# Two interleaved softmax-sum chains on GpSimd, with block-0 tail work rescheduled in the last pair

A Trainium2 kernel in raw Bass, reviewed for correctness before it was run.

## The reference

~~~python
import numpy as np
import jax
import jax.numpy as jnp
def _softmax(x, axis=-1):
    return jax.nn.softmax(x, axis=axis)
def _gelu(x):
    return jax.nn.gelu(x, approximate=True)
def _silu(x):
    return jax.nn.silu(x)
def _sigmoid(x):
    return jax.nn.sigmoid(x)
def _layernorm(x, axis=-1, eps=1e-05):
    m = jnp.mean(x, axis=axis, keepdims=True)
    v = jnp.var(x, axis=axis, keepdims=True)
    return (x - m) / jnp.sqrt(v + eps)
def _scatter_add(tgt, idx, src, axis=0):
    return tgt.at[idx].add(src)
def _segment_sum(src, seg, n):
    return jax.ops.segment_sum(src, seg, n)
kernel_name = 'mk_xattn_ffn_d1_seqx_r4_ae9dfa'
def setup_inputs(seed: int=0):
    np.random.seed(seed)
    _w = jnp.asarray
    def _rec_inputs():
        import jax
        import jax.numpy as jnp
        _rk = jax.random.key(seed)
        x = -0.0002928 + 1 * jax.random.normal(jax.random.fold_in(_rk, 1), (1, 2048, 256), jnp.float32)
        _lenS = 2048 - jax.random.randint(jax.random.fold_in(_rk, 7), (1,), 0, max(1, 2048 // 4) + 1, jnp.int32)
        _lenS2 = 1601 - jax.random.randint(jax.random.fold_in(_rk, 8), (1,), 0, max(1, 1601 // 4) + 1, jnp.int32)
        _ctx_768P = jax.random.normal(jax.random.fold_in(_rk, 11), (1, 16, 192), jnp.float32)
        _ctx_768c = jax.random.dirichlet(jax.random.fold_in(_rk, 511), 0.3 * jnp.ones((16,), jnp.float32), (1, 1601))
        _ctx_768t = jnp.einsum('bsk,bkd->bsd', _ctx_768c, _ctx_768P)
        _ctx_768t = _ctx_768t * jax.lax.rsqrt(jnp.mean(jnp.square(_ctx_768t)) + 1e-12) * 0.953939
        ctx_768 = 2.09791e-05 + 1.00001 * (_ctx_768t + 0.3 * jax.random.normal(jax.random.fold_in(_rk, 611), (1, 1601, 192), jnp.float32))
        _validS = jnp.arange(2048)[None, :] < _lenS[:, None]
        _validS2 = jnp.arange(1601)[None, :] < _lenS2[:, None]
        _causal = jnp.tril(jnp.ones((2048, 2048), dtype=bool))
        mask_BxS2_bf1 = jnp.ones((1, 1601), dtype=bool)
        return (x, ctx_768, mask_BxS2_bf1)
    x, ctx_768, mask_BxS2_bf1 = _rec_inputs()
    def _L0_xattn_setup():
        import jax, jax.numpy as jnp
        import numpy as np
        import math
        B, N, M = (4, 256, 256)
        DIM, CTX_DIM = (256, 192)
        HEADS, DIM_HEAD = (16, 64)
        INNER = HEADS * DIM_HEAD
        def layer_norm(t, g, eps=1e-05):
            mean = jnp.mean(t, axis=-1, keepdims=True)
            var = jnp.mean((t - mean) ** 2, axis=-1, keepdims=True)
            return (t - mean) * jax.lax.rsqrt(var + eps) * g
        key = jax.random.key(seed)
        ks = jax.random.split(key, 8)
        return {'x': jax.random.normal(ks[0], (B, N, DIM), jnp.float32), 'context': jax.random.normal(ks[1], (B, M, CTX_DIM), jnp.float32), 'mask': jnp.ones((B, M), dtype=bool), 'g_norm': jnp.ones((DIM,), jnp.float32), 'null_kv': jax.random.normal(ks[2], (2, DIM_HEAD), jnp.float32), 'Wq': jax.random.normal(ks[3], (DIM, INNER), jnp.float32) * DIM ** (-0.5), 'Wkv': jax.random.normal(ks[4], (CTX_DIM, 2 * INNER), jnp.float32) * CTX_DIM ** (-0.5), 'Wout': jax.random.normal(ks[5], (INNER, DIM), jnp.float32) * INNER ** (-0.5), 'g_out': jnp.ones((DIM,), jnp.float32)}
    _L0_xattn_all = _L0_xattn_setup()
    _L0_xattn_in = {k: v for k, v in _L0_xattn_all.items() if k in ('g_norm', 'null_kv', 'Wq', 'Wkv', 'Wout', 'g_out')}
    del _L0_xattn_all
    def _L0_ffn_setup():
        import jax, jax.numpy as jnp
        import numpy as np
        import math
        D_IN = 256
        FEATURES = (1024, 1024, 256)
        BATCH, SEQ = (8, 512)
        def _conn_dense(kernel_bool, x):
            w = jnp.where(kernel_bool, jnp.float32(1.0), jnp.float32(-1.0))
            return x @ w
        key = jax.random.key(seed)
        kx, kk0, kk1, kk2 = jax.random.split(key, 4)
        x = jax.random.normal(kx, (BATCH, SEQ, D_IN), dtype=jnp.float32)
        k0 = jax.random.randint(kk0, (2 * D_IN, FEATURES[0]), 0, 2).astype(jnp.bool_)
        k1 = jax.random.randint(kk1, (FEATURES[0], FEATURES[1]), 0, 2).astype(jnp.bool_)
        k2 = jax.random.randint(kk2, (FEATURES[1], FEATURES[2]), 0, 2).astype(jnp.bool_)
        s0 = jnp.asarray(1.0 / math.sqrt(2 * D_IN), dtype=jnp.float32)
        s1 = jnp.asarray(1.0 / math.sqrt(FEATURES[0]), dtype=jnp.float32)
        s2 = jnp.asarray(1.0 / math.sqrt(FEATURES[1]), dtype=jnp.float32)
        return {'x': x, 'k0': k0, 'k1': k1, 'k2': k2, 's0': s0, 's1': s1, 's2': s2}
    _L0_ffn_all = _L0_ffn_setup()
    _L0_ffn_in = {k: v for k, v in _L0_ffn_all.items() if k in ('k0', 'k1', 'k2', 's0', 's1', 's2')}
    del _L0_ffn_all
    return {'x': x, 'ctx_768': ctx_768, 'mask_BxS2_bf1': mask_BxS2_bf1, 'L0_xattn_g_norm': _L0_xattn_in['g_norm'], 'L0_xattn_null_kv': _L0_xattn_in['null_kv'], 'L0_xattn_Wq': _L0_xattn_in['Wq'], 'L0_xattn_Wkv': _L0_xattn_in['Wkv'], 'L0_xattn_Wout': _L0_xattn_in['Wout'], 'L0_xattn_g_out': _L0_xattn_in['g_out'], 'L0_ffn_k0': _L0_ffn_in['k0'], 'L0_ffn_k1': _L0_ffn_in['k1'], 'L0_ffn_k2': _L0_ffn_in['k2'], 'L0_ffn_s0': _L0_ffn_in['s0'], 'L0_ffn_s1': _L0_ffn_in['s1'], 'L0_ffn_s2': _L0_ffn_in['s2']}
def reference(x, ctx_768, mask_BxS2_bf1, L0_xattn_g_norm, L0_xattn_null_kv, L0_xattn_Wq, L0_xattn_Wkv, L0_xattn_Wout, L0_xattn_g_out, L0_ffn_k0, L0_ffn_k1, L0_ffn_k2, L0_ffn_s0, L0_ffn_s1, L0_ffn_s2):
    import jax
    import jax.numpy as jnp
    def _L0_xattn_ref(x, context, mask, g_norm, null_kv, Wq, Wkv, Wout, g_out):
        import jax, jax.numpy as jnp
        import numpy as np
        import math
        B, N, M = (4, 256, 256)
        DIM, CTX_DIM = (256, 192)
        HEADS, DIM_HEAD = (16, 64)
        INNER = HEADS * DIM_HEAD
        def layer_norm(t, g, eps=1e-05):
            mean = jnp.mean(t, axis=-1, keepdims=True)
            var = jnp.mean((t - mean) ** 2, axis=-1, keepdims=True)
            return (t - mean) * jax.lax.rsqrt(var + eps) * g
        b = x.shape[0]
        scale = DIM_HEAD ** (-0.5)
        sqrt_scale = math.sqrt(scale)
        x = layer_norm(x, g_norm)
        q = x @ Wq
        kv = context @ Wkv
        k, v = jnp.split(kv, 2, axis=-1)
        def to_heads(t):
            return t.reshape(b, t.shape[1], HEADS, DIM_HEAD).transpose(0, 2, 1, 3)
        q, k, v = (to_heads(q), to_heads(k), to_heads(v))
        nk = jnp.broadcast_to(null_kv[0], (b, HEADS, 1, DIM_HEAD))
        nv = jnp.broadcast_to(null_kv[1], (b, HEADS, 1, DIM_HEAD))
        k = jnp.concatenate([nk, k], axis=2)
        v = jnp.concatenate([nv, v], axis=2)
        q = q * sqrt_scale
        k = k * sqrt_scale
        sim = jnp.einsum('bhid,bhjd->bhij', q, k)
        max_neg = -jnp.finfo(sim.dtype).max
        full_mask = jnp.pad(mask, ((0, 0), (1, 0)), constant_values=True)
        sim = jnp.where(full_mask[:, None, None, :], sim, max_neg)
        attn = jax.nn.softmax(sim.astype(jnp.float32), axis=-1).astype(sim.dtype)
        out = jnp.einsum('bhij,bhjd->bhid', attn, v)
        out = out.transpose(0, 2, 1, 3).reshape(b, -1, INNER)
        out = out @ Wout
        return layer_norm(out, g_out)
    def _L0_ffn_ref(x, k0, k1, k2, s0, s1, s2):
        import jax, jax.numpy as jnp
        import numpy as np
        import math
        D_IN = 256
        FEATURES = (1024, 1024, 256)
        BATCH, SEQ = (8, 512)
        def _conn_dense(kernel_bool, x):
            w = jnp.where(kernel_bool, jnp.float32(1.0), jnp.float32(-1.0))
            return x @ w
        h = jnp.concatenate([x, -x], axis=-1)
        h = s0 * _conn_dense(k0, h)
        h = jax.nn.relu(h) * 2
        h = s1 * _conn_dense(k1, h)
        h = jax.nn.relu(h) * 2
        h = s2 * _conn_dense(k2, h)
        return h
    x = x + _L0_xattn_ref(_layernorm(x, axis=-1), ctx_768, mask_BxS2_bf1, L0_xattn_g_norm, L0_xattn_null_kv, L0_xattn_Wq, L0_xattn_Wkv, L0_xattn_Wout, L0_xattn_g_out)
    x = x + _L0_ffn_ref(_layernorm(x, axis=-1), L0_ffn_k0, L0_ffn_k1, L0_ffn_k2, L0_ffn_s0, L0_ffn_s1, L0_ffn_s2)
    return x
_drawn_inputs = setup_inputs
def setup_inputs(seed=0):
    import zlib
    import numpy as np
    out = dict(_drawn_inputs(seed))
    spreads = {'L0_xattn_g_norm': (1.0, 0.2), 'L0_xattn_g_out': (1.0, 0.2)}
    factors = {'L0_xattn_null_kv': 8.0}
    for name, (base, spread) in spreads.items():
        noise = np.random.default_rng([zlib.crc32(name.encode()), seed]).standard_normal(out[name].shape)
        drawn = base * np.exp(spread * noise) if base else spread * noise
        out[name] = jnp.asarray(drawn.astype(out[name].dtype))
    for name, factor in factors.items():
        out[name] = (out[name] * factor).astype(out[name].dtype)
    return out
~~~

## The kernel before

This version passed the check below.

Parts that the change does not touch are left out, as marked.

~~~python
from contextlib import ExitStack
import concourse.bass as bass
from concourse import mybir
F32 = mybir.dt.float32
F32R = mybir.dt.float32r
U8 = mybir.dt.uint8
ALU = mybir.AluOpType
ACT = mybir.ActivationFunctionType
AX = mybir.AxisListType
P = 128
SEQ, DIM = 2048, 256
CTX, CDIM = 1601, 192
HEADS, HD = 16, 64
INNER = HEADS * HD
PAIRS = HEADS // 2
QT = SEQ // P
QB, QW = 4, 512
DC = DIM // P
KEYS = CTX + 1
KT = (KEYS + P - 1) // P
KPAD = KT * P
NULL_TILE, NULL_ROW = CTX // P, CTX % P
CAUG = CDIM + 2
C1 = CAUG - P
KCH = KPAD // 4
MXW = 512
MXF = KEYS // MXW
MXR = KEYS - MXF * MXW
MXJ = 4 * MXF + 1
QH = QT // 2
SW = QW // 2
FF = 1024
FK = FF // P
EPS = 1e-5
SCALE = float(HD) ** -0.5
MASKED = -30000.0
STEPS = QB * KT
CYCLES = STEPS // 2
RING = 8
S_BUFS = 2
BY_VECTOR = {QB * PAIRS - 1: (5, 6, 7, 8)}
BY_TENSOR = {b: (12,) for b in range(QB * PAIRS - QB, QB * PAIRS - 1)} | {QB * PAIRS - 1: (11, 12)}
assert STEPS % 2 == 0 and (STEPS - RING // 2) % RING == 0
assert MXF == 3 and 0 < MXR and MXR % 2 == 0 and 4 * MXR <= 512 and KPAD % 4 == 0
CT_N = (KT + 1) // 2
XT_N = QT // 2
V_BESIDE_K = [0, 2, 2, 3]
K_AT, Q_AT, MX_AT, L_AT, C_AT = (4, 5, 6, 10), (11, 14, 18, 19), (22, 3, 9, 16), (9, 15, 22, 2), (17, 18)
RECIP_AT = (11, 17, 24, 4)
HEAD_SA = 8
W1_AT = {17: (0, 1, 2), 18: (3, 4, 5), 21: (6,), 22: (7,)}
W0_AT = {18: 0, 19: 1, 21: 2, 22: 3}
ALL_BY_VECTOR = CYCLES * (PAIRS - 1) + 18
def plan_pair(first, last):
    plan = [{"pre": [], "post": [], "C": [], "spare": []} for _ in range(CYCLES)]
    stream = [(0, qb, j) for qb in range(1, QB) for j in range(MXJ)][HEAD_SA:]
    if not last:
        stream += [(1, 0, j) for j in range(MXJ)] + [(1, 1, j) for j in range(HEAD_SA)]
    x = 0
    for c in range(CYCLES):
        for where in ("pre", "post"):
            if x < len(stream):
                plan[c][where].append((x, stream[x]))
                x += 1
# ... lines 65 to 90 left out
PLAN_FIRST, X_FIRST, Y_FIRST, THIRD_FIRST = plan_pair(True, False)
PLAN, X_PAIR, Y_PAIR, THIRD_PAIR = plan_pair(False, False)
PLAN_LAST, X_LAST, Y_LAST, _ = plan_pair(False, True)
# ... lines 94 to 119 left out
            y += 1
    return out, x, y
HEAD, HEAD_X, HEAD_Y = plan_head()
def spare_bank(c):
    ended = sum(c > (KT * (qb + 1) - 1) // 2 + 1 for qb in range(QB - 1))
    return 1 - ended % 2, ended
def third_bank(c):
    return spare_bank(c)[0] if c else 0
def y_before(plan, step):
    return sum(len(plan[i]["spare"]) for i in range(step // 2 + 1))
def sums_of(b):
    return [kt for kt in range(KT) if kt not in BY_VECTOR.get(b, ()) + BY_TENSOR.get(b, ())]
def sums_until(b):
    return 1 + sum(len(sums_of(a)) - 1 for a in range(b))
def freed_by(b, kt):
    return sums_until(b) + max(sums_of(b).index(kt), 1)
def sums_job(plan, dn, qb):
    return next(y for at in plan for y, job in at["spare"] if job == ("L", dn, qb))
def seeds_until(step):
    k, odd = divmod(step, 2)
    if k < ALL_BY_VECTOR:
        return k + 1, 2 * k + 1 + odd
    return ALL_BY_VECTOR + 2 * (k - ALL_BY_VECTOR) + 1 + odd, 2 * ALL_BY_VECTOR
def plan_chain():
    roots, steps = [], []
    for k in range(8):
        if k < 4:
            roots.append(("A", k))
# ... lines 148 to 152 left out
ROOT, ORDER = plan_chain()
CHAIN_N = len(ORDER)
# ... lines 155 to 158 left out
def xattn_ffn_kernel(nc, x, ctx_in, mask, g_norm, null_kv, wq, wkv, wout, g_out, k0, k1, k2, s0, s1, s2, out):
    v_dram = nc.dram_tensor("v_scratch", [PAIRS, P, KT, P], F32, kind="Internal").ap()
    o_dram = nc.dram_tensor("o_scratch", [PAIRS, P, SEQ], F32, kind="Internal").ap()
    s_dram = nc.dram_tensor("s_scratch", [PAIRS, QB, 2, QW], F32, kind="Internal").ap()
    m_dram = nc.dram_tensor("m_scratch", [PAIRS, QB, 2, QW], F32, kind="Internal").ap()
    r_dram = nc.dram_tensor("r_scratch", [PAIRS, QB, 2, QW], F32, kind="Internal").ap()
    with ExitStack() as es:
        def psum(name, shape):
            return es.enter_context(nc.psum_tensor(name, shape, F32))
        def sem(name):
            return es.enter_context(nc.semaphore(name))
# ... lines 170 to 246 left out
        assert at["spent"] <= end_tail0, (at["spent"], end_tail0)
        xres = sb("xres", [P, QT, DIM], region="tail0")
        w0 = sb("w0", [P, DC, FF], F32R, region="tail0")
        w1 = [sb("w1_0", [P, FF], F32R, region="tail0")]
        cst = [sb(f"cst{r}", [P, 2, 6], region="tail0") for r in range(2)]
        cmv = [sb(f"cmv{r}", [P, 2, 2], region="tail0") for r in range(2)]
        cve = [sb(f"cve{r}", [P, 2], region="tail0") for r in range(2)]
        crs = [sb(f"crs{r}", [P, 2], region="tail0") for r in range(2)]
        assert at["tail0"] <= end_spent, (at["tail0"], end_spent)
        at["late"] = end_all
        attn = [sb(f"attn{r}", [P, DIM], region="spent") for r in range(2)]
        assert at["spent"] <= end_tail0, (at["spent"], end_tail0)
        w1 += [sb(f"w1_{k}", [P, FF], F32R, region="late") for k in range(1, FK)]
        otb = sb("otb", [P, PAIRS, QW], region="late")
        acc_d = sb("acc_d", [P, 2, QW], region="sum")
        fT = [sb(f"fT{m}", [P, QW], region="shift") for m in range(DC)]
        assert at["late"] <= nc.sbuf_usable_end, (at["late"], nc.sbuf_usable_end)
        yhi = sb("yhi", [P, DC, QW], F32R, region="tail1")
        ylo = sb("ylo", [P, DC, QW], F32R, region="tail1")
        h0hi = sb("h0hi", [P, FK, QW], F32R, region="tail1")
        assert at["tail1"] <= end_early
        h0lo = sb("h0lo", [P, FK, QW], F32R, region="tail1")
        assert at["tail1"] <= end_early + 3 * 2 * QW * 4
        h1hi = sb("h1hi", [P, FK, QW], F32R, region="tail1")
        h1lo = sb("h1lo", [P, FK, QW], F32R, region="tail1")
        w2 = sb("w2", [P, FK, DIM], F32R, region="tail1")
        assert at["tail1"] <= end_all, (at["tail1"], end_all)
        ysb = [sb(f"ysb{r}", [P, DIM], region="raw") for r in range(2)]
        obuf = [sb(f"obuf{r}", [P, 2, DIM], region="raw") for r in range(2)]
# ... lines 276 to 348 left out
        def head_x(j):
            return ps_s[0] if j % 2 else ps_x
        def y_count(j, pair):
            if pair is None:
                return j
# ... lines 354 to 356 left out
        def y_bank(c, j, pair):
            return ps_o[j % 2] if pair is None else ps_o[spare_bank(c)[0]]
        def slot(u, s):
            return (STEPS * u + s) % RING
        FIRST_PAIR, LAST_PAIR = (0, 0, 0), (PAIRS - 1, (PAIRS - 1) // 2, (PAIRS - 1) % 2)
# ... lines 362 to 381 left out
        def _(sp):
# ... lines 383 to 462 left out
            def load_ot(b):
                sp.dma_start(otb[:, :, :], o_dram[:, :, bass.ds(b * QW, QW)].rearrange("k p q -> p k q")).then_inc(ot_loaded, 16)
            def body(pair, plan, first, last):
                n, half, u = pair
                nn, nhalf, nu = after(pair)
# ... lines 468 to 471 left out
                if not first:
                    store_o(n - 1, 2)
                    sp.wait_ge(pv_done, RING + STEPS * n)
                if not last:
                    sp.dma_start(vp[nu][:, :, :], v_dram[nn]).then_inc(v_loaded[nu], 16)
# ... lines 477 to 499 left out
                if last:
                    sp.wait_ge(y0_var, 2)
                    sp.wait_ge(o_stored[1], 16 * (2 * PAIRS - 1))
                    load_ot(1)
# ... lines 504 to 533 left out
        def _(gp):
# ... lines 535 to 546 left out
                gp.memset(wkp1[u][CDIM - P:C1, :], 0.0).then_inc(init, 1)
            gp.wait_ge(init, 4)
            gp.memset(epscol[:, :], EPS)
            gp.memset(minus_one[:, :], -1.0)
            gp.memset(minus_half[:, :], -0.5)
            gp.memset(eps2col[:, :], EPS * EPS).then_inc(init, 1)
            gp.memset(ctxA[:, 0:NULL_TILE, CDIM + 1:CAUG], 0.0).then_inc(null_set, 1)
            gp.wait_ge(clear_ctx, 1)
            gp.affine_select(out=ctxA[:, NULL_TILE, CDIM + 1:CAUG], in_=ctxA[:, NULL_TILE, CDIM + 1:CAUG],
                             compare_op=ALU.not_equal, fill=1.0, base=-NULL_ROW, pattern=[[0, 1]],
                             channel_multiplier=1).then_inc(null_set, 1)
            gp.memset(mx[:, :, :], 0.0).then_inc(init, 1)
            def add(n, u, qb, i):
                b = blocks(n, qb)
                a = acc[qb % 2][:, :, :]
                kt = sums_of(b)[i]
                gp.wait_ge(p_made, S_BUFS + STEPS * n + KT * qb + kt + 1)
                term = prob[:, slot(u, KT * qb + kt), :, :]
                gp.wait_ge(sums_p, sums_until(b) + i - 1)
                so_far = prob[:, slot(u, KT * qb), :, :] if i == 1 else a
                gp.tensor_tensor(a, so_far, term, ALU.add).then_inc(sums_p, 1)
            def normalise_o(n, qb):
                b = blocks(n, qb)
                gp.wait_ge(r_loaded, 32 * (b + 1))
                gp.wait_ge(o_copied, b + 1)
                gp.tensor_tensor(o_sb[qb % 2][:, :], o_sb[qb % 2][:, :], rb[:, :], ALU.mult).then_inc(norm_done, 1)
            def root_of_block_0(r):
                gp.wait_ge(y0_var, 2 + r)
                gp.tensor_scalar(y0var[r][:, :], y0mv[r][:, :, 1], EPS, None, ALU.add).then_inc(y0_root, 1)
                gp.tensor_scalar(y0nm[r][:, :], y0mv[r][:, :, 0], -1.0, None, ALU.mult).then_inc(y0_root, 1)
                gp.wait_ge(y0_root, 4 * r + 1)
                gp.tensor_tensor(y0rs[r][:, :], y0var[r][:, :], minus_half[:, :], ALU.pow).then_inc(y0_root, 1)
                gp.wait_ge(y0_root, 4 * r + 3)
                gp.tensor_tensor(y0nm[r][:, :], y0nm[r][:, :], y0rs[r][:, :], ALU.mult).then_inc(y0_root, 1)
            def body(pair, plan, first, last):
                n, half, u = pair
                for qb in range(QB):
                    order = sums_of(blocks(n, qb))
                    for i in range(1, len(order)):
                        if last and qb == 2 and order[i] == 11:
                            root_of_block_0(0)
                        if last and qb == 3 and order[i] == 9:
                            root_of_block_0(1)
                        add(n, u, qb, i)
                        if qb == 0 and i == 1 and not first:
                            normalise_o(n - 1, 2)
                    if qb == 0 and not first:
                        normalise_o(n - 1, 3)
                    if qb:
                        if qb < 3:
                            normalise_o(n, qb - 1)
            gp.sem_inc(sums_p, 1)
            gp.wait_ge(init, 6)
            pair_loop(gp, body)
            def root(i, r, n):
                gp.wait_ge(cv_made, n + 1)
                gp.tensor_tensor(cve[i % 2][:, r:r + 1], cmv[i % 2][:, r, 1:2], epscol[:, :], ALU.add).then_inc(cve_made, 1)
                gp.wait_ge(cve_made, n + 1)
                gp.tensor_tensor(crs[i % 2][:, r:r + 1], cve[i % 2][:, r:r + 1], minus_half[:, 0:1], ALU.pow).then_inc(crs_made, 1)
# ... lines 606 to 614 left out
        def _(act):
            act.sem_inc(p_made, S_BUFS)
            act.sem_inc(f_free, 3)
            def spare(c, j, job, pair):
                at = y_count(j, pair)
                ps = y_bank(c, j, pair)
                if job[0] in "KQ":
                    nxt, _, nu = after(pair)
                    act.wait_ge(y_job_made, at + 1)
                    if job[0] == "K":
                        cols = slice(job[2] * KCH, (job[2] + 1) * KCH)
# ... lines 626 to 629 left out
                elif job[0] == "MX":
                    _, dn, qb = job
                    n = 0 if pair is None else pair[0] + dn
                    b = blocks(n, qb)
                    act.wait_ge(y_job_made, at + 1)
                    if b >= 2:
                        act.wait_ge(shift_stored, 16 * (b - 1))
# ... lines 637 to 639 left out
                else:
                    _, dn, qb = job
                    b = blocks(pair[0] + dn, qb)
                    act.wait_ge(y_job_made, at + 1)
                    if not (is_first(pair) and b == 0):
                        act.wait_ge(s_stored, 32 * b)
                    act.activation(s_sb[:, :], ps[:, 0:SW], ACT.Copy).then_inc(s_copied, 1)
                    act.wait_ge(s_copied, b + 1)
                    act.sem_inc(y_job_free, 1)
            def copy_o(n, qb, first):
                b = blocks(n, qb)
                act.wait_ge(pv_done, RING + KT * (b + 1))
# ... lines 652 to 669 left out
            for n, job in HEAD:
                if job[0] == "CT":
# ... lines 672 to 675 left out
                    act.activation(cT0[:, cols], ps_tr[i % 2][:, 0:tiles * P], ACT.Copy)
                    act.activation(cT1[:, cols], ps_tr[i % 2][0:C1, 2 * P:(2 + tiles) * P], ACT.Copy).then_inc(tr_free, 1)
                    if i >= CT_N - 2:
                        root()
# ... lines 680 to 696 left out
            def load_ffn_weights(i):
# ... lines 698 to 707 left out
                else:
                    act.dma_start(gout[:, :], g_out.unsqueeze(0).broadcast_to([P, DIM])).then_inc(ld_gout, 16)
            def last_sums():
                act.wait_ge(y_job_made, y_count(Y_LAST, LAST_PAIR) + 1)
                act.wait_ge(s_stored, 32 * (QB * PAIRS - 1))
                act.activation(s_sb[:, :], ps_last[:, 0:SW], ACT.Copy).then_inc(s_copied, 1)
            def scale_block_0(r, tiles):
                act.wait_ge(y0_root, 4 * (r + 1))
                for t in tiles:
                    act.activation(y0[:, t, :], (xres if r else y0)[:, t, :], ACT.Identity, bias=y0nm[r][:, t:t + 1],
                                   scale=y0rs[r][:, t:t + 1]).then_inc(y0_scaled, 1)
            def seed(n, c):
                if CYCLES * n + c >= ALL_BY_VECTOR:
                    return
                for s in (2 * c, 2 * c + 1):
# ... lines 723 to 725 left out
                    if n or c:
                        act.wait_ge(p_made, STEPS * n + s + 1)
                    elif s == 0:
                        act.wait_ge(x_free, HEAD_X)
                    else:
                        act.wait_ge(vh_free, 2 * KT)
                    heads = slice(0, 2) if s % 2 else slice(1, 2)
                    act.activation(ps_s[s % S_BUFS][:, heads, :], shift[qb % 2][:, heads, :], ACT.Copy).then_inc(seeded_a, 1)
            def body(pair, plan, first, last):
                n, half, u = pair
                if first:
                    seed(0, 0)
                for c in range(CYCLES):
                    for s in (2 * c, 2 * c + 1):
                        kt = s % KT
                        act.wait_ge(s_made, STEPS * n + s + 1)
                        if s >= RING or not first:
                            old = s - RING if s >= RING else s - RING + STEPS
                            m = n if s >= RING else n - 1
                            act.wait_ge(pv_done, STEPS * n + s + 1)
                            b = blocks(m, old // KT)
                            if old % KT in BY_TENSOR.get(b, ()):
                                act.wait_ge(y_job_made, y_count(sums_job(plan, m - n, old // KT), pair) + 1)
                            else:
                                act.wait_ge(sums_p, freed_by(b, old % KT))
                        act.activation(prob[:, slot(u, s), :, :], ps_s[s % S_BUFS][:, :, :], ACT.Exp,
                                       bias=keybias[:, kt:kt + 1], scale=SCALE).then_inc(p_made, 1)
                    if c < CYCLES - 1:
                        seed(n, c + 1)
# ... lines 755 to 761 left out
                    for qb in range(QB - 1):
                        if c == (KT * (qb + 1) - 1) // 2 + 1:
                            copy_o(n, qb, first)
                    for j, job in plan[c]["spare"]:
                        spare(c, j, job, pair)
                    if n == PAIRS - 2 and c >= 21:
                        load_ffn_weights(c - 21)
                    if last and c == 1:
                        act.wait_ge(pv_done, RING + STEPS * n)
                        act.dma_start(xres[:, :, :], x[0].rearrange("(t p) d -> p t d", p=P)).then_inc(ld_res, 16)
                    for k in W1_AT.get(c, ()) if last else ():
                        act.wait_ge(ld_raw, 48)
                        act.activation(w1[k][:, :], k1raw[:, k, :], ACT.Identity, bias=minus_one[:, :], scale=2.0).then_inc(w1_made, 1)
                    if last and c in (19, 20):
                        scale_block_0(0, range(2 * c - 38, 2 * c - 36))
                    if last and c in (23, 24):
                        scale_block_0(1, range(2 * c - 46, 2 * c - 44))
                if last:
                    for h in range(2):
                        act.wait_ge(t_made, 2 * h + 2)
                        act.activation(yhi[:, :, 2 * h * P:(2 * h + 2) * P], ps_x[:, h, :].rearrange("p (c q) -> p c q", c=DC),
                                       ACT.Copy).then_inc(yhi_made, 2)
                    copy_o(n, QB - 1, False)
                    last_sums()
            act.activation(preload[:, 1:2], epscol[:, :], ACT.Exp)
            act.wait_ge(keybias_made, 2)
            pair_loop(act, body)
            def round_y(b, t):
                act.wait_ge(t_made, turns_before(b) + t + 1)
                act.activation(yhi[:, :, t * P:(t + 1) * P], ps_t[t % 2][:, 0:DIM].rearrange("p (c q) -> p c q", c=DC),
                               ACT.Copy).then_inc(yhi_made, 1)
            def chain(b, k):
                if 4 <= k < 8:
                    round_y(b, k - 4)
# ... lines 796 to 803 left out
            def tail(b, with_next):
# ... lines 805 to 807 left out
                if start:
                    act.wait_ge(sums_p, sums_until(QB * PAIRS))
                for m in range(8):
                    if start and m in (3, 4):
                        half = slice(4 * (m - 3), 4 * (m - 2))
                        act.activation(w2[:, half, :], k2raw[:, half, :], ACT.Identity, bias=minus_one[:, :], scale=2.0).then_inc(w2_made, 1)
                    if with_next:
                        chain(b + 1, m)
# ... lines 816 to 829 left out
        def _(dve):
# ... lines 831 to 840 left out
            dve.wait_ge(null_set, 2)
            dve.tensor_scalar(ctxA[:, :, CDIM], m13[:, :], -1.0, 1.0, ALU.mult, ALU.add).then_inc(flag_made, 1)
            dve.tensor_tensor(keybias[:, :], m13[:, :], ctxA[:, :, CDIM + 1], ALU.add).then_inc(keybias_made, 1)
            dve.wait_ge(keybias_made, 1)
            dve.tensor_scalar(keybias[:, :], keybias[:, :], -1.0, -MASKED, ALU.add, ALU.mult).then_inc(keybias_made, 1)
            dve.wait_ge(gT_made, 1)
            dve.tensor_copy(gcol[:, :], ps_o[1][:, 0:DC]).then_inc(gcol_made, 1)
# ... lines 848 to 855 left out
            def statistics(c):
# ... lines 857 to 860 left out
                for t in range(4 * c, 4 * c + 4):
                    got = dve.bn_aggr(mv[:, t, :], st[:, t, :])
                got.then_inc(ln_var, 1)
            def normalise(c):
                dve.wait_ge(ln_sd, c + 1)
# ... lines 866 to 868 left out
                for t in range(4 * c, 4 * c + 4):
                    dve.tensor_scalar(xs[:, t, :], xs[:, t, :], mv[:, t, 0:1], rs[:, t:t + 1],
                                      ALU.subtract, ALU.mult).then_inc(ln_out, 1)
            def rest_of_keys(c, j, pair):
                nxt, _, nu = after(pair)
# ... lines 874 to 887 left out
            def maxima(j, job, pair, ps, halves=None):
                dn, qb, i = job
                at = x_count(j, pair)
                if i == 0 and pair is not None or qb:
                    dve.wait_ge(mx_made, blocks(0 if pair is None else pair[0] + dn, qb))
                dve.wait_ge(x_made, at + 1)
                if halves is not None:
# ... lines 895 to 912 left out
            def normalise_late(qb):
# ... lines 914 to 916 left out
                dve.wait_ge(norm_done, b)
                dve.tensor_tensor(o_sb[qb % 2][:, :], o_sb[qb % 2][:, :], rb[:, :], ALU.mult).then_inc(norm_done, 1)
            def add_four(n, u, qb):
                b = blocks(n, qb)
                tiles = BY_VECTOR[b]
                first = slot(u, KT * qb + tiles[0])
                dve.wait_ge(p_made, S_BUFS + STEPS * n + KT * qb + tiles[-1] + 1)
                for g in range(2):
                    dve.reduce_sum(acc_d[:, g, :], prob[:, first:first + 4, g, :].rearrange("p r q -> p q r"), AX.X).then_inc(sums_d, 1)
            def statistics_of_block_0(i, j):
                at = x_count(j, LAST_PAIR)
                dve.wait_ge(x_made, at + 1)
                dve.wait_ge(pv_done, RING + STEPS * (PAIRS - 1))
                for t in range(2 * i, 2 * i + 2):
                    dve.bn_stats(y0st[:, t, :], ps_x[:, t % 2, 0:DIM]).then_inc(y0_stats, 1)
                dve.wait_ge(y0_stats, 2 * i + 2)
                for t in range(2 * i, 2 * i + 2):
                    dve.tensor_copy(y0[:, t, :], ps_x[:, t % 2, 0:DIM]).then_inc(y0_step, 1)
                for t in range(2 * i, 2 * i + 2):
                    got = dve.bn_aggr(y0mv[0][:, t, :], y0st[:, t, :])
                got.then_inc(y0_var, 1)
                dve.wait_ge(y0_step, 2 * i + 2)
                dve.sem_inc(x_free, 1)
            statistics(0)
            statistics(1)
            normalise(0)
            normalise(1)
            beside_k = {0: lambda: statistics(2), 1: lambda: statistics(3), 2: lambda: normalise(2), 3: lambda: normalise(3)}
            for j, job in HEAD:
                if job[0] == "K":
                    rest_of_keys(job[1], j, None)
                    beside_k[job[1]]()
                elif job[0] == "Q":
                    rest_of_queries(job[1], j, None)
                elif job[0] == "SA":
                    maxima(j, (0,) + job[1:], None, head_x(j))
            def attn_block_0():
                dve.wait_ge(y0_scaled, 4)
                dve.wait_ge(ld_gout, 16)
                dve.wait_ge(ld_res, 16)
                dve.tensor_tensor(y0[:, :, :], y0[:, :, :], gout[:, :].unsqueeze(1).broadcast_to([P, 4, DIM]), ALU.mult).then_inc(y0_step, 1)
                dve.wait_ge(y0_step, 5)
                dve.tensor_tensor(xres[:, 0:4, :], xres[:, 0:4, :], y0[:, :, :], ALU.add).then_inc(y0_step, 1)
                dve.wait_ge(y0_step, 6)
                for t in range(4):
                    dve.bn_stats(y0st[:, t, :], xres[:, t, :]).then_inc(y0_stats, 1)
                dve.wait_ge(y0_stats, 8)
                for t in range(4):
                    got = dve.bn_aggr(y0mv[1][:, t, :], y0st[:, t, :])
                got.then_inc(y0_var, 1)
            def split_small_weights(q):
                if q == 0:
                    dve.wait_ge(ld_raw, 48)
                    dve.wait_ge(ld_g, 48)
                    dve.wait_ge(pv_done, RING + STEPS * (PAIRS - 1))
                    dve.tensor_scalar(s2x8[:, :], scol[:, 2:3], 8.0, None, ALU.mult).then_inc(s2_made, 1)
                cols = slice(q * DIM, (q + 1) * DIM)
                dve.tensor_tensor(w0[:, :, cols], k0raw[:, 0:DC, cols], k0raw[:, DC:2 * DC, cols], ALU.subtract).then_inc(w0_made, 1)
            def seed(n, c):
                alone = CYCLES * n + c >= ALL_BY_VECTOR
                for s in (2 * c, 2 * c + 1) if alone else (2 * c,):
                    qb, kt = s // KT, s % KT
                    if kt < 2:
                        dve.wait_ge(shift_set[qb], 16 * (n + 1))
                    if n or c:
                        dve.wait_ge(p_made, STEPS * n + s + 1)
                    else:
                        dve.wait_ge(x_free, HEAD_X)
                    heads = slice(0, 2) if alone else slice(0, 1)
                    dve.tensor_copy(ps_s[s % S_BUFS][:, heads, :], shift[qb % 2][:, heads, :]).then_inc(seeded_v, 1)
            def body(pair, plan, first, last):
                n, half, u = pair
                if first:
                    seed(0, 0)
                for c in range(CYCLES):
                    for j, job in plan[c]["pre"]:
                        maxima(j, job, pair, ps_x, None if plan[c]["third"] is None else (third_bank(c), 1 - third_bank(c)))
                    for j, job in plan[c - 1]["spare"] if c else []:
                        if job[0] == "K":
                            rest_of_keys(job[2], j, pair)
                        elif job[0] == "Q":
                            rest_of_queries(job[2], j, pair)
                    for j, job in plan[c]["post"]:
                        maxima(j, job, pair, post_bank(c, plan))
                    if c < CYCLES - 1:
                        seed(n, c + 1)
                    elif not last:
                        seed(n + 1, 0)
                    for j, i in plan[c]["C"]:
                        statistics_of_block_0(i, j)
                    for qb in range(QB):
                        if RECIP_AT[qb] == c and not (first and qb == 3):
                            invert(n - 1 if qb == 3 else n, qb, first and qb == 0)
                    if last and c in W0_AT:
                        split_small_weights(W0_AT[c])
                    if last and c == 20:
                        attn_block_0()
                    if last and c == 24:
                        add_four(n, u, 3)
            pair_loop(dve, body)
            def chain(b, k):
                base = CHAIN_N * (b - 1)
                def step(instruction, key):
                    instruction.then_inc(cstep, 1)
                    dve.wait_ge(cstep, base + ORDER[key])
                if k < 4:
                    i = k
                    dve.wait_ge(c_made, 4 * (b - 1) + i + 1)
                    step(dve.bn_stats(cst[i % 2][:, 0, :], ps_c[i % 2][:, 0:DIM]), ("A1", i))
                    dve.sem_inc(stood, 1)
                    dve.bn_aggr(cmv[i % 2][:, 0, :], cst[i % 2][:, 0, :]).then_inc(cv_made, 1)
                if 1 <= k < 5:
                    i = k - 1
                    dve.wait_ge(crs_made, 8 * (b - 1) + ROOT[("A", i)] + 1)
                    dve.tensor_scalar(attn[i % 2][:, :], ps_c[i % 2][:, 0:DIM], cmv[i % 2][:, 0, 0:1], crs[i % 2][:, 0:1],
                                      ALU.subtract, ALU.mult).then_inc(c_free, 1)
                    dve.wait_ge(c_free, 2 + 4 * (b - 1) + i + 1)
                    step(dve.tensor_tensor(attn[i % 2][:, :], attn[i % 2][:, :], gout[:, :], ALU.mult), ("B2", i))
# ... lines 1035 to 1038 left out
                    dve.sem_inc(stood, 1)
                    dve.bn_aggr(cmv[i % 2][:, 1, :], cst[i % 2][:, 1, :]).then_inc(cv_made, 1)
                if 2 <= k < 6:
                    i = k - 2
# ... lines 1043 to 1046 left out
                    dve.tensor_scalar(ysb[i % 2][:, :], xr, cmv[i % 2][:, 1, 0:1], crs[i % 2][:, 1:2],
                                      ALU.subtract, ALU.mult).then_inc(y_made, 1)
                if 4 <= k < 8:
                    rest_of_y(b, k - 4)
# ... lines 1051 to 1070 left out
            def tail(b, with_next):
# ... lines 1072 to 1076 left out
                if start:
                    dve.wait_ge(sums_p, sums_until(QB * PAIRS))
                    dve.wait_ge(y_job_made, y_count(Y_LAST, LAST_PAIR) + 1)
                for j in range(8):
                    if start and j == 5:
# ... lines 1082 to 1089 left out
                for t in range(4):
                    dve.wait_ge(t_made, 8 * b + (8 if with_next else 4) + t + 1)
                    dve.wait_ge(out_stored[t // 2], 16 * (1 + b))
                    xr = xres[:, bass.ds(4 * b + t, 1), :].rearrange("p a d -> p (a d)")
                    dve.tensor_tensor(obuf[t // 2][:, t % 2, :], ps_t[t % 2][:, 0:DIM], xr, ALU.add).then_inc(res_made, 1)
                    dve.wait_ge(res_made, 4 * b + t + 1)
                    dve.sem_inc(t_free, 1)
# ... lines 1097 to 1106 left out
        def _(pe):
# ... lines 1108 to 1112 left out
            pe.transpose(ps_o[1][:, 0:DC], grow[:, :], ident[0:DC, 0:DC]).then_inc(gT_made, 1)
            def project_v(h, part):
                kt, half = h // 2, h % 2
                keys, cols = slice(kt * P, (kt + 1) * P), slice(half * 512, (half + 1) * 512)
# ... lines 1117 to 1153 left out
            def spare(c, j, job, pair, plan=None):
# ... lines 1155 to 1171 left out
                if job[0] == "K":
# ... lines 1173 to 1181 left out
                    for g in range(2):
                        last = pe.matmul(ps[rows(g), 0:KCH], wkp1[nu][:, rows(g)], cT1[:, cols], start=False, stop=True)
                    last.then_inc(y_job_made, 1)
                elif job[0] == "Q":
                    i = job[2]
# ... lines 1187 to 1189 left out
                    for k in range(DC):
                        for g in range(2):
                            last = pe.matmul(ps[rows(g), :], wqp[:, k, rows(g)], xT[:, k, cols], start=(k == 0), stop=(k == DC - 1))
                    last.then_inc(y_job_made, 1)
                elif job[0] == "MX":
                    _, dn, qb = job
                    n = 0 if pair is None else pair[0] + dn
                    pe.wait_ge(mx_made, blocks(n, qb) + 1)
                    if pair is None:
                        pe.wait_ge(init, 6)
                    pe.matmul(ps[0:HD, 0:P], mx[:, qb % 2, :], ident[:, :], start=True, stop=True).then_inc(y_job_made, 1)
                else:
                    _, dn, qb = job
                    sums(ps, pair[0] + dn, qb)
            def sums(ps, n, qb):
                b = blocks(n, qb)
                terms = [prob[:, slot(n % 2, KT * qb + kt), :, :] for kt in BY_TENSOR.get(b, ())] + [acc[qb % 2]]
                for i, term in enumerate(terms):
                    if i == len(terms) - 1:
                        pe.wait_ge(sums_p, sums_until(b + 1))
                    for q in range(4):
                        cols = slice(q % 2 * SW, (q % 2 + 1) * SW)
                        last = pe.matmul(ps[quarter(q), 0:SW], ones[:, 0:32], term[:, q // 2, cols], start=(i == 0), stop=(i == len(terms) - 1))
                last.then_inc(y_job_made, 1)
            for n, job in HEAD:
                if job[0] == "CT":
                    i = job[1]
                    if i == 0:
                        pe.wait_ge(flag_made, 1)
                    pe.wait_ge(ctx_masked, i + 1)
                    if i >= 2:
# ... lines 1221 to 1261 left out
            def values(n, u, s, plan, pair):
                qb, kt = s // KT, s % KT
                if kt == 0:
                    pe.wait_ge(y_job_free, y_count(y_before(plan, s), pair))
                    if qb >= 2 or not is_first(pair):
                        pe.wait_ge(o_copied, blocks(n, qb) - 1)
                pe.wait_ge(p_made, S_BUFS + STEPS * n + s + 1)
                for g in range(2):
                    last = pe.matmul(ps_o[qb % 2][rows(g), :], vp[u][:, kt, rows(g)], prob[:, slot(u, s), g, :],
                                     start=(kt == 0), stop=(kt == KT - 1))
                last.then_inc(pv_done, 1)
            def last_sums(u):
                b = QB * PAIRS - 1
                pe.wait_ge(sums_p, sums_until(b + 1))
                pe.wait_ge(sums_d, 2)
                terms = [acc[(QB - 1) % 2], acc_d] + [prob[:, slot(u, STEPS - KT + kt), :, :] for kt in BY_TENSOR[b]]
                for i, term in enumerate(terms):
                    for q in range(4):
                        cols = slice(q % 2 * SW, (q % 2 + 1) * SW)
                        last = pe.matmul(ps_last[quarter(q), 0:SW], ones[:, 0:32], term[:, q // 2, cols], start=(i == 0), stop=(i == len(terms) - 1))
                last.then_inc(y_job_made, 1)
            def turn_block_0():
                pe.wait_ge(x_free, x_count(X_LAST, LAST_PAIR))
                pe.wait_ge(y0_scaled, 8)
                for t in range(4):
                    for c in range(DC):
                        last = pe.transpose(ps_x[:, t // 2, (2 * c + t % 2) * P:(2 * c + t % 2 + 1) * P],
                                            y0[:, t, c * P:(c + 1) * P], ident[:, :])
                    last.then_inc(t_made, 1)
            def body(pair, plan, first, last):
                n, half, u = pair
                pe.wait_ge(k_lo, 4 * (n + 1))
# ... lines 1294 to 1400 left out
_INS = ["x", "ctx_768", "mask_BxS2_bf1", "L0_xattn_g_norm", "L0_xattn_null_kv", "L0_xattn_Wq", "L0_xattn_Wkv",
        "L0_xattn_Wout", "L0_xattn_g_out", "L0_ffn_k0", "L0_ffn_k1", "L0_ffn_k2", "L0_ffn_s0", "L0_ffn_s1", "L0_ffn_s2"]
def kernel(**inputs):
# ... lines 1404 to 1408 left out
    for name in _INS:
# ... lines 1410 to 1413 left out
        args.append(nc.dram_tensor(f"in_{name}", a.shape, mybir.dt.from_np(a.dtype), kind="ExternalInput").ap())
    out = nc.dram_tensor("out", (1, SEQ, DIM), F32, kind="ExternalOutput").ap()
# ... lines 1416 to 1419 left out
~~~

## The change

The softmax denominators are summed on GpSimd by one serial chain of adds per query block, where each add waits for the one before it. The change splits blocks before `ONE_SUM` into an even and an odd chain. Each add then waits only for the add two places back, and each chain starts by adding two probability tiles at once, which saves one add per block. The odd accumulators use the space of `w1_6` and `w1_7` until those weights are written, and TensorE adds both chains in its ones-matmul. In the last pair the w0 split moves earlier, `attn_block_0` is spread over three cycles, and the second scaling moves one cycle later.

~~~diff
--- before.py
+++ after.py
@@ -48,9 +48,10 @@
 K_AT, Q_AT, MX_AT, L_AT, C_AT = (4, 5, 6, 10), (11, 14, 18, 19), (22, 3, 9, 16), (9, 15, 22, 2), (17, 18)
 RECIP_AT = (11, 17, 24, 4)
 HEAD_SA = 8
 W1_AT = {17: (0, 1, 2), 18: (3, 4, 5), 21: (6,), 22: (7,)}
-W0_AT = {18: 0, 19: 1, 21: 2, 22: 3}
+W0_AT = {17: (0, 1), 18: (2, 3)}
+ONE_SUM = QB * PAIRS - 2
 ALL_BY_VECTOR = CYCLES * (PAIRS - 1) + 18
 def plan_pair(first, last):
     plan = [{"pre": [], "post": [], "C": [], "spare": []} for _ in range(CYCLES)]
     stream = [(0, qb, j) for qb in range(1, QB) for j in range(MXJ)][HEAD_SA:]
@@ -128,12 +129,18 @@
 def y_before(plan, step):
     return sum(len(plan[i]["spare"]) for i in range(step // 2 + 1))
 def sums_of(b):
     return [kt for kt in range(KT) if kt not in BY_VECTOR.get(b, ()) + BY_TENSOR.get(b, ())]
+def adds_of(b):
+    tiles = sums_of(b)
+    if b >= ONE_SUM:
+        return [(0, tiles[0:2])] + [(0, (kt,)) for kt in tiles[2:]]
+    chains = [(0, tiles[0:2]), (1, tiles[2:4])] + [(i % 2, (kt,)) for i, kt in enumerate(tiles[4:])]
+    return chains
 def sums_until(b):
-    return 1 + sum(len(sums_of(a)) - 1 for a in range(b))
+    return 1 + sum(len(adds_of(a)) for a in range(b))
 def freed_by(b, kt):
-    return sums_until(b) + max(sums_of(b).index(kt), 1)
+    return sums_until(b) + next(k for k, (_, tiles) in enumerate(adds_of(b)) if kt in tiles) + 1
 def sums_job(plan, dn, qb):
     return next(y for at in plan for y, job in at["spare"] if job == ("L", dn, qb))
 def seeds_until(step):
     k, odd = divmod(step, 2)
@@ -255,12 +262,14 @@
         assert at["tail0"] <= end_spent, (at["tail0"], end_spent)
         at["late"] = end_all
         attn = [sb(f"attn{r}", [P, DIM], region="spent") for r in range(2)]
         assert at["spent"] <= end_tail0, (at["spent"], end_tail0)
+        at["odd"] = end_all + (FK - 3) * FF * 4
         w1 += [sb(f"w1_{k}", [P, FF], F32R, region="late") for k in range(1, FK)]
         otb = sb("otb", [P, PAIRS, QW], region="late")
         acc_d = sb("acc_d", [P, 2, QW], region="sum")
         fT = [sb(f"fT{m}", [P, QW], region="shift") for m in range(DC)]
+        acc_odd = [sb(f"acc_odd{r}", [P, 2, QW], region="odd") for r in range(2)]
         assert at["late"] <= nc.sbuf_usable_end, (at["late"], nc.sbuf_usable_end)
         yhi = sb("yhi", [P, DC, QW], F32R, region="tail1")
         ylo = sb("ylo", [P, DC, QW], F32R, region="tail1")
         h0hi = sb("h0hi", [P, FK, QW], F32R, region="tail1")
@@ -555,17 +564,21 @@
             gp.affine_select(out=ctxA[:, NULL_TILE, CDIM + 1:CAUG], in_=ctxA[:, NULL_TILE, CDIM + 1:CAUG],
                              compare_op=ALU.not_equal, fill=1.0, base=-NULL_ROW, pattern=[[0, 1]],
                              channel_multiplier=1).then_inc(null_set, 1)
             gp.memset(mx[:, :, :], 0.0).then_inc(init, 1)
-            def add(n, u, qb, i):
+            def add(n, u, qb, k):
                 b = blocks(n, qb)
-                a = acc[qb % 2][:, :, :]
-                kt = sums_of(b)[i]
-                gp.wait_ge(p_made, S_BUFS + STEPS * n + KT * qb + kt + 1)
-                term = prob[:, slot(u, KT * qb + kt), :, :]
-                gp.wait_ge(sums_p, sums_until(b) + i - 1)
-                so_far = prob[:, slot(u, KT * qb), :, :] if i == 1 else a
-                gp.tensor_tensor(a, so_far, term, ALU.add).then_inc(sums_p, 1)
+                chain, tiles = adds_of(b)[k]
+                sum_to = acc_odd[qb % 2][:, :, :] if chain else acc[qb % 2][:, :, :]
+                terms = [prob[:, slot(u, KT * qb + kt), :, :] for kt in tiles]
+                if tiles:
+                    gp.wait_ge(p_made, S_BUFS + STEPS * n + KT * qb + tiles[-1] + 1)
+                if len(terms) < 2:
+                    terms.insert(0, sum_to)
+                one_behind = b >= ONE_SUM or not tiles
+                if sums_until(b) + k - 1 + one_behind > 0:
+                    gp.wait_ge(sums_p, sums_until(b) + k - 1 + one_behind)
+                gp.tensor_tensor(sum_to, terms[0], terms[1], ALU.add).then_inc(sums_p, 1)
             def normalise_o(n, qb):
                 b = blocks(n, qb)
                 gp.wait_ge(r_loaded, 32 * (b + 1))
                 gp.wait_ge(o_copied, b + 1)
@@ -580,16 +593,16 @@
                 gp.tensor_tensor(y0nm[r][:, :], y0nm[r][:, :], y0rs[r][:, :], ALU.mult).then_inc(y0_root, 1)
             def body(pair, plan, first, last):
                 n, half, u = pair
                 for qb in range(QB):
-                    order = sums_of(blocks(n, qb))
-                    for i in range(1, len(order)):
-                        if last and qb == 2 and order[i] == 11:
+                    adds = adds_of(blocks(n, qb))
+                    for k in range(len(adds)):
+                        if last and qb == 2 and 11 in adds[k][1]:
                             root_of_block_0(0)
-                        if last and qb == 3 and order[i] == 9:
+                        if last and qb == 3 and 9 in adds[k][1]:
                             root_of_block_0(1)
-                        add(n, u, qb, i)
-                        if qb == 0 and i == 1 and not first:
+                        add(n, u, qb, k)
+                        if qb == 0 and k == 0 and not first:
                             normalise_o(n - 1, 2)
                     if qb == 0 and not first:
                         normalise_o(n - 1, 3)
                     if qb:
@@ -770,13 +783,15 @@
                         act.wait_ge(pv_done, RING + STEPS * n)
                         act.dma_start(xres[:, :, :], x[0].rearrange("(t p) d -> p t d", p=P)).then_inc(ld_res, 16)
                     for k in W1_AT.get(c, ()) if last else ():
                         act.wait_ge(ld_raw, 48)
+                        act.wait_ge(sums_p, sums_until(ONE_SUM))
+                        act.wait_ge(y_job_made, y_count(sums_job(plan, 0, 1), pair) + 1)
                         act.activation(w1[k][:, :], k1raw[:, k, :], ACT.Identity, bias=minus_one[:, :], scale=2.0).then_inc(w1_made, 1)
                     if last and c in (19, 20):
                         scale_block_0(0, range(2 * c - 38, 2 * c - 36))
-                    if last and c in (23, 24):
-                        scale_block_0(1, range(2 * c - 46, 2 * c - 44))
+                    if last and c in (24, 25):
+                        scale_block_0(1, range(2 * c - 48, 2 * c - 46))
                 if last:
                     for h in range(2):
                         act.wait_ge(t_made, 2 * h + 2)
                         act.activation(yhi[:, :, 2 * h * P:(2 * h + 2) * P], ps_x[:, h, :].rearrange("p (c q) -> p c q", c=DC),
@@ -949,22 +964,26 @@
                 elif job[0] == "Q":
                     rest_of_queries(job[1], j, None)
                 elif job[0] == "SA":
                     maxima(j, (0,) + job[1:], None, head_x(j))
-            def attn_block_0():
-                dve.wait_ge(y0_scaled, 4)
-                dve.wait_ge(ld_gout, 16)
-                dve.wait_ge(ld_res, 16)
-                dve.tensor_tensor(y0[:, :, :], y0[:, :, :], gout[:, :].unsqueeze(1).broadcast_to([P, 4, DIM]), ALU.mult).then_inc(y0_step, 1)
+            def attn_block_0(part):
+                if part == 0:
+                    dve.wait_ge(y0_scaled, 4)
+                    dve.wait_ge(ld_gout, 16)
+                    dve.wait_ge(ld_res, 16)
+                    dve.tensor_tensor(y0[:, :, :], y0[:, :, :], gout[:, :].unsqueeze(1).broadcast_to([P, 4, DIM]), ALU.mult).then_inc(y0_step, 1)
+                    return
+                half = slice(2 * part - 2, 2 * part)
                 dve.wait_ge(y0_step, 5)
-                dve.tensor_tensor(xres[:, 0:4, :], xres[:, 0:4, :], y0[:, :, :], ALU.add).then_inc(y0_step, 1)
-                dve.wait_ge(y0_step, 6)
-                for t in range(4):
+                dve.tensor_tensor(xres[:, half, :], xres[:, half, :], y0[:, half, :], ALU.add).then_inc(y0_step, 1)
+                dve.wait_ge(y0_step, 5 + part)
+                for t in range(2 * part - 2, 2 * part):
                     dve.bn_stats(y0st[:, t, :], xres[:, t, :]).then_inc(y0_stats, 1)
-                dve.wait_ge(y0_stats, 8)
-                for t in range(4):
-                    got = dve.bn_aggr(y0mv[1][:, t, :], y0st[:, t, :])
-                got.then_inc(y0_var, 1)
+                if part == 2:
+                    dve.wait_ge(y0_stats, 8)
+                    for t in range(4):
+                        got = dve.bn_aggr(y0mv[1][:, t, :], y0st[:, t, :])
+                    got.then_inc(y0_var, 1)
             def split_small_weights(q):
                 if q == 0:
                     dve.wait_ge(ld_raw, 48)
                     dve.wait_ge(ld_g, 48)
@@ -1001,17 +1020,17 @@
                     if c < CYCLES - 1:
                         seed(n, c + 1)
                     elif not last:
                         seed(n + 1, 0)
+                    for q in W0_AT.get(c, ()) if last else ():
+                        split_small_weights(q)
                     for j, i in plan[c]["C"]:
                         statistics_of_block_0(i, j)
                     for qb in range(QB):
                         if RECIP_AT[qb] == c and not (first and qb == 3):
                             invert(n - 1 if qb == 3 else n, qb, first and qb == 0)
-                    if last and c in W0_AT:
-                        split_small_weights(W0_AT[c])
-                    if last and c == 20:
-                        attn_block_0()
+                    if last and 20 <= c <= 22:
+                        attn_block_0(c - 20)
                     if last and c == 24:
                         add_four(n, u, 3)
             pair_loop(dve, body)
             def chain(b, k):
@@ -1202,11 +1221,11 @@
                     _, dn, qb = job
                     sums(ps, pair[0] + dn, qb)
             def sums(ps, n, qb):
                 b = blocks(n, qb)
-                terms = [prob[:, slot(n % 2, KT * qb + kt), :, :] for kt in BY_TENSOR.get(b, ())] + [acc[qb % 2]]
+                terms = [prob[:, slot(n % 2, KT * qb + kt), :, :] for kt in BY_TENSOR.get(b, ())] + ([acc_odd[qb % 2]] if b < ONE_SUM else []) + [acc[qb % 2]]
                 for i, term in enumerate(terms):
-                    if i == len(terms) - 1:
+                    if i == len(BY_TENSOR.get(b, ())):
                         pe.wait_ge(sums_p, sums_until(b + 1))
                     for q in range(4):
                         cols = slice(q % 2 * SW, (q % 2 + 1) * SW)
                         last = pe.matmul(ps[quarter(q), 0:SW], ones[:, 0:32], term[:, q // 2, cols], start=(i == 0), stop=(i == len(terms) - 1))
~~~

## The check

The check is the build for the chip, then a run in the instruction-level simulator with its race detector on. The run must end, and the outputs must be finite and agree with the reference within bounds. The ways it can end:

A. it passes
B. a data race: two accesses to the same memory (SBUF, PSUM or DRAM) that nothing orders, a PSUM bank conflict among them
C. a semaphore race: a wait that different increments can meet, or an increment or clear that is not ordered with a wait and can change what the wait sees
D. deadlock or hang: instructions wait on each other for ever, whether the build finds the cycle, the simulator stops, or the run times out
E. NaN or inf turns up in an output or on the way
F. wrong values: finite, but they differ from the reference by more than the check allows
G. a read of memory that was never written or still holds another tile's data, or an access out of bounds
H. the build refuses the kernel: no space, an operand or instruction that the hardware rules do not allow, or a check of the builder such as low-precision accumulation
I. the chip stops the program with an error

## The review, before the run

**Chain order on GpSimd.** For b < 28, `adds_of` gives (0,1), (2,3) and then nine single tiles, so 11 adds. Blocks 28 and 29 have 10, block 30 has 11 and block 31 has 6. Add k leaves `sums_p` at `sums_until(b)+k+1`. With `one_behind` false, add k waits for `sums_until(b)+k-1`, which is the completion of add k-2. From k=2 the chain is `i % 2` with i=k-2, so add k-2 is on the same chain and the read-after-write is covered.

Add k-1 may still be in flight, but it writes the other accumulator. At a block boundary, k=0 writes the accumulator of the other parity. Blocks 30 and 31 keep the full wait. The only skipped wait is b=0, k=0, where the value would be 0. Waiting for the first of two GpSimd increments in flight is already done in `root_of_block_0` with `y0_root`, so the pattern is not new.

**Ring slots.** `freed_by` finds the add that holds the tile and adds one. Before `ONE_SUM`, tiles 0 and 1 are free after the first add, and tiles 2 and 3 after the second. That second add needs no exp later than that of tile 3, while the reuse comes eight steps later, so there is no cycle. In the last pair, exp reaches back only to step 43, which is tile 4 of block 31. The tiles that have no GpSimd add there are never looked up.

**TensorE sums.** For b < 28 the terms are `[acc_odd, acc]`, with the wait at i=0. For 28 and 29 a prob tile comes first, with the wait at i=1. For 30 there is no odd term. `sums_until(b + 1)` covers both chains. Start and stop follow the list length, and the four outputs sit in separate quadrants, as they already did for blocks 28 to 30. `acc_odd` is F32 like `acc_d`, which already meets the same `ones`.

**Reuse of acc_odd two blocks later.** The writer waits on `p_made` for tile 3 of block b. That exp follows scores that PE issues after the sums job of b-2. The jobs are at cycles 9, 15, 22 and next-pair 2, against block starts near 13, 19.5, 26 and 32.5. This is the ordering that `acc` already relied on.

**Alias with w1.** `odd` starts at end_all + 5·4096, exactly at `w1_6`. The two 4 KiB accumulators end where `otb` begins. The last users are blocks 28 and 29. ACT writes w1 only after `sums_until(ONE_SUM)` and after sums job ("L",0,1) on `y_job_made`. ACT already meets that second wait in its own spare job at cycle 15, so it cannot hang at 17. No later add touches the area.

**attn_block_0.** `y0_step` runs 4, 5, 6, 7 against waits 5, 6 and 7. `y0_stats` reaches 8 and `y0_var` reaches 3. ACT's second scaling follows `y0_root` 8, which follows all of these.

**Cycles 24 and 25.** Tiles 0,1 and then 2,3 give `y0_scaled` 8. GpSimd's second root precedes the add of tile 9 and needs DVE cycle 22. DVE's seeds for each following cycle precede these parts. No exp waits for tile 9 or later, so these engines cannot wait in a ring.

**w0 split.** The loads were issued in pair 6, and the `pv_done` guard at q=0 is kept. Four increments of `w0_made` remain.

**Least trust.** Two hidden places remain. One is where PE calls `turn_block_0`, which waits for `y0_scaled` 8. That now comes after exps 50 and 51, so the call must follow the scores of those steps. ACT consumes `t_made` only after its cycle loop, which fits a late call. The other is whether any start-up buffer lies beyond `end_all`, where `acc_odd` is now written from the first block. By tile 3, PE has passed all head jobs, so only a DMA read still in flight could clash.

**Numerics.** The change only regroups fp32 sums.

Chances: A 84%, B 5%, C 1%, D 5%, E 0.5%, F 2%, G 1%, H 1%, I 0.5%.
Forecast: A.

## The result

The version passed the check. It also gave the right result on a Trainium2 chip.

## Which parts matter

Each of these was run through the same check:

- the change without its part at lines 559 to 591 (from `def add(n, u, qb, i):`) of the kernel before: failed with a data race ("RaceCondition: Single-core race (core 0) / WRITE(prob_88) without proper synchronization with prior op READ(prob_88) which is Pool instruction #23, but this WRITE is only synchronized with Pool instructions through #22. / Prior Instruction I-903 :  PL TensorTensor wait:S[sums_p]>=3 out=[dt.float32@acc0_91_set:[[1024, 128], [1, 1024]]] in=[dt.float32@acc0_91_set:[[1024, 128], [1, 1024]], dt.float32@prob_88_set+3072:[[8192, 128], [1, 1024]]] op=AluOpType.add  update:S[sums_p]++1")
- the change without its part at lines 774 to 778 (from `act.activation(w1[k][:, :], k1raw[:, k, :], ACT.Identity, bias=minus_o`) of the kernel before: passed the check

## Why

The forecast was A and the check passed; the chip result was also right.

**Ring slots against the new add count.** This is the place where a run decides. For block 0, `adds_of` puts tiles 0 and 1 in the first add and tiles 2 and 3 in the second. With `sums_until(0)` equal to 1, `freed_by(0, 3)` is 1 + 1 + 1 = 3, and `sums_p` reaches 3 when the add that reads tile 3 completes. ACT waits for that value before it writes the slot again.

Leaving out the new GpSimd `add` and its loop, while keeping the new counts, failed with a data race. The old code adds one tile at a time, so tile 3 is read by the add with i = 3, which waits for 1 + 3 - 1 = 3 and leaves `sums_p` at 4. The message agrees: "PL TensorTensor wait:S[sums_p]>=3", reading `prob_88_set+3072`. At 1024 elements per slot, 3072 is slot 3, which is tile 3 of block 0. The overwrite was "only synchronized with Pool instructions through #22", and the read is #23. The producer and the helpers `sums_until` and `freed_by` must therefore agree on the number of adds and on what each reads.

**Two chains with a looser wait.** For b below `ONE_SUM`, add k waits for `sums_until(b) + k - 1`, which is the completion of add k-2. `(i % 2, (kt,)) for i, kt in enumerate(tiles[4:])` alternates so that add k-2 is on the same accumulator. Add k-1 may be in flight, but it writes the other one. Starting the alternation with chain 1 would make add 2 read `acc_odd` while add 1 may still write it (not run). Blocks 30 and 31 use one chain, and `one_behind` gives them the full wait.

**TensorE reads of both chains.** The terms are the BY_TENSOR tiles, then `acc_odd`, then `acc`. The wait moved to `if i == len(BY_TENSOR.get(b, ())):`, before the first accumulator. Keeping it at the last term would have let the matmul read `acc_odd` before `sums_until(b + 1)` (not run).

**`acc_odd` over `w1_6` and `w1_7`.** The offset 5 · 4096 lands exactly on `w1_6`, and two 4 KiB accumulators fill it and `w1_7`. ACT writes these two weights at cycles 21 and 22 of the last pair. The last readers of `acc_odd` are the sums of block 29.

The run without the part at lines 774 to 778 leaves out the two new waits before `act.activation(w1[k]...` and also puts the second scaling back at cycles 23 and 24. It passed, so in this check the reuse is ordered without those waits. The likely order is an earlier one. `L_AT` gives 15 for query block 1, and ACT's spare job there already runs `act.wait_ge(y_job_made, at + 1)` before its cycle 21. PE's sums themselves wait for every add through block 29. The placement lines are left out, so this is an inference.

**Last-pair counts.** `y0_step` reaches 4, 5, 6, 7 against waits 5, 6, 7. `y0_stats` reaches 8, `y0_var` 3, and `y0_scaled` 8 after cycles 24 and 25. Tile 9 of block 31 waits behind the second root. No ring reuse in that pair needs it, since the last step, 51, replaces step 43, which is tile 4.

**Not settled.** No run isolates the move of `w0` or the split of `attn_block_0`. The later scaling was taken back only together with the two waits, and that run passed, so the check does not need it. Where PE calls `turn_block_0`, and what else lies near `end_all`, is not shown; only the passing runs speak for them.

## On a chip

Here the chip run was right too, so little stays open. The Trainium skill's "GPSIMD Engine Reference" says that consecutive Pool instructions are no barrier between the Q7 cores, which a looser wait exposes more; each core serves its own 16 partitions of these elementwise adds. A single right result does not exclude every timing, and nothing shown gives the speed gained.

## The review in hindsight

The review was right. The deciding steps were counting the adds per block (11, 10, 11, 6), showing that "add k-2 is on the same chain", and checking that `freed_by` names the add that really reads the tile. The run without the new GpSimd part failed at exactly that coupling, on tile 3 of block 0.

One gap, though no false statement, is in the alias paragraph: "ACT writes w1 only after `sums_until(ONE_SUM)` and after sums job ("L",0,1)". It names only the two new waits as the ordering, yet the next sentence says that ACT already meets the second in its spare job at cycle 15. Since PE's sums wait for the adds through block 29, both waits then look redundant, and the run without them passed. The review used the fact only to rule out a hang.

The precedent it cites for the looser wait ("so the pattern is not new") bears on whether the check accepts a wait on the first of two increments in flight. For the data itself the alternation of accumulators was the argument that mattered. The two places it trusted least sit in left-out lines, and the run found no fault there.

## What to carry to other kernels

When a chain of adds is regrouped, recount three things together: increments per block, the value at which each source buffer is free, and which add actually reads that buffer. A mismatch of one add can be a data race, as the run without the producer's part showed. When a wait is loosened to two places back, check that the instruction in between writes nothing that the later one reads or writes, and reads nothing that the later one writes, at block boundaries too. A wait added for aliased memory may already be implied by an earlier wait on the same engine, so trace that before calling it the guard.
